# Finer-grained start of the input load, and regrouped accumulating matmuls in the expert up-projection

A Trainium2 kernel in raw Bass, reviewed for correctness before it was run.

## The reference

~~~python
import numpy as np
import jax
import jax.numpy as jnp
def _softmax(x, axis=-1):
    return jax.nn.softmax(x, axis=axis)
def _gelu(x):
    return jax.nn.gelu(x, approximate=True)
def _silu(x):
    return jax.nn.silu(x)
def _sigmoid(x):
    return jax.nn.sigmoid(x)
def _layernorm(x, axis=-1, eps=1e-05):
    m = jnp.mean(x, axis=axis, keepdims=True)
    v = jnp.var(x, axis=axis, keepdims=True)
    return (x - m) / jnp.sqrt(v + eps)
def _scatter_add(tgt, idx, src, axis=0):
    return tgt.at[idx].add(src)
def _segment_sum(src, seg, n):
    return jax.ops.segment_sum(src, seg, n)
kernel_name = 'mk_prb_d1_jaxref_r8_c88366'
def setup_inputs(seed: int=0):
    np.random.seed(seed)
    _w = jnp.asarray
    def _L0_attn_setup():
        import jax, jax.numpy as jnp
        import numpy as np
        import math
        H = 128
        S = 16
        K = 4
        INNER = 2 * H
        BATCH, L = (2, 512)
        def _linrec_combine(c1, c2):
            a1, b1 = c1
            a2, b2 = c2
            return (a1 * a2, a2 * b1 + b2)
        key = jax.random.key(seed)
        ks = jax.random.split(key, 8)
        x = jax.random.normal(ks[0], (BATCH, L, H), dtype=jnp.float32)
        W_in = jax.random.normal(ks[1], (2 * INNER, H), dtype=jnp.float32) * 0.02
        conv_w = jax.random.normal(ks[2], (INNER, 1, K), dtype=jnp.float32) * 0.1
        conv_b = jnp.zeros((INNER,), dtype=jnp.float32)
        W_x = jax.random.normal(ks[3], (2 * S + INNER, INNER), dtype=jnp.float32) * 0.02
        W_dt = jax.random.normal(ks[4], (INNER, INNER), dtype=jnp.float32) * 0.02
        u = jax.random.uniform(ks[5], (INNER,), dtype=jnp.float32)
        b_dt = jnp.exp(u * (math.log(0.1) - math.log(0.001)) + math.log(0.001))
        A_log = jnp.log(jnp.broadcast_to(jnp.arange(1, S + 1, dtype=jnp.float32), (INNER, S)))
        D = jnp.ones((INNER,), dtype=jnp.float32)
        W_out = jax.random.normal(ks[6], (H, INNER), dtype=jnp.float32) * 0.02
        return {'x': x, 'W_in': W_in, 'conv_w': conv_w, 'conv_b': conv_b, 'W_x': W_x, 'W_dt': W_dt, 'b_dt': b_dt, 'A_log': A_log, 'D': D, 'W_out': W_out}
    _L0_attn_in = _L0_attn_setup()
    def _L0_ffn_setup():
        import jax, jax.numpy as jnp
        import numpy as np
        B, S, D = (4, 256, 128)
        E, H, TOP_K = (8, 256, 2)
        key = jax.random.key(seed)
        k_x, k_g, k_w1, k_w2, k_w3 = jax.random.split(key, 5)
        s_d = 1.0 / np.sqrt(D)
        s_h = 1.0 / np.sqrt(H)
        return {'x': jax.random.normal(k_x, (B, S, D), dtype=jnp.float32), 'w_gate': jax.random.normal(k_g, (D, E), dtype=jnp.float32) * s_d, 'w1': jax.random.normal(k_w1, (E, D, H), dtype=jnp.float32) * s_d, 'w3': jax.random.normal(k_w3, (E, D, H), dtype=jnp.float32) * s_d, 'w2': jax.random.normal(k_w2, (E, H, D), dtype=jnp.float32) * s_h}
    _L0_ffn_in = _L0_ffn_setup()
    _d = {'L0_attn_x': _L0_attn_in['x'], 'L0_attn_W_in': _L0_attn_in['W_in'], 'L0_attn_conv_w': _L0_attn_in['conv_w'], 'L0_attn_conv_b': _L0_attn_in['conv_b'], 'L0_attn_W_x': _L0_attn_in['W_x'], 'L0_attn_W_dt': _L0_attn_in['W_dt'], 'L0_attn_b_dt': _L0_attn_in['b_dt'], 'L0_attn_A_log': _L0_attn_in['A_log'], 'L0_attn_D': _L0_attn_in['D'], 'L0_attn_W_out': _L0_attn_in['W_out'], 'L0_ffn_w_gate': _L0_ffn_in['w_gate'], 'L0_ffn_w1': _L0_ffn_in['w1'], 'L0_ffn_w3': _L0_ffn_in['w3'], 'L0_ffn_w2': _L0_ffn_in['w2']}
    _x0 = _d['L0_attn_x']
    _d['L0_attn_x'] = jax.random.normal(jax.random.fold_in(jax.random.key(seed), 1), (32, 256, 128), dtype=_x0.dtype)
    del _x0
    return _d
def reference(L0_attn_x, L0_attn_W_in, L0_attn_conv_w, L0_attn_conv_b, L0_attn_W_x, L0_attn_W_dt, L0_attn_b_dt, L0_attn_A_log, L0_attn_D, L0_attn_W_out, L0_ffn_w_gate, L0_ffn_w1, L0_ffn_w3, L0_ffn_w2):
    def _L0_attn_ref(x, W_in, conv_w, conv_b, W_x, W_dt, b_dt, A_log, D, W_out):
        import jax, jax.numpy as jnp
        import numpy as np
        import math
        H = 128
        S = 16
        K = 4
        INNER = 2 * H
        BATCH, L = (2, 512)
        def _linrec_combine(c1, c2):
            a1, b1 = c1
            a2, b2 = c2
            return (a1 * a2, a2 * b1 + b2)
        xz = jnp.einsum('blh,ih->bli', x, W_in)
        x_proj, z = jnp.split(xz, 2, axis=-1)
        xc = jnp.transpose(x_proj, (0, 2, 1))
        xc = jax.lax.conv_general_dilated(xc, conv_w, window_strides=(1,), padding=[(K - 1, 0)], dimension_numbers=('NCH', 'OIH', 'NCH'), feature_group_count=INNER)
        xc = xc + conv_b[None, :, None]
        x_conv = jax.nn.silu(jnp.transpose(xc, (0, 2, 1)))
        x_ssm = jnp.einsum('bli,oi->blo', x_conv, W_x)
        Bm = x_ssm[..., :S]
        Cm = x_ssm[..., S:2 * S]
        dt_in = x_ssm[..., 2 * S:]
        dt = jax.nn.softplus(jnp.einsum('bli,oi->blo', dt_in, W_dt) + b_dt)
        alpha = jax.nn.sigmoid(dt * 0.1)
        B_gate = jax.nn.sigmoid(jnp.mean(Bm, axis=-1, keepdims=True))
        gated = (1.0 - alpha) * B_gate * x_conv
        alpha_c = jnp.clip(alpha, 0.01, 0.99)
        _, h = jax.lax.associative_scan(_linrec_combine, (alpha_c, gated), axis=1)
        C_gate = jax.nn.sigmoid(jnp.mean(Cm, axis=-1, keepdims=True))
        y = h * C_gate + D * x_conv
        y = y * jax.nn.silu(z)
        out = jnp.einsum('bli,hi->blh', y, W_out)
        return out
    def _L0_ffn_ref(x, w_gate, w1, w3, w2):
        import jax, jax.numpy as jnp
        import numpy as np
        B, S, D = (4, 256, 128)
        E, H, TOP_K = (8, 256, 2)
        bsz, seq_len, embed_dim = x.shape
        xt = x.reshape(-1, embed_dim)
        T = xt.shape[0]
        logits = xt @ w_gate
        top_logits, sel = jax.lax.top_k(logits, TOP_K)
        probs = jax.nn.softmax(top_logits, axis=-1).astype(x.dtype)
        h = jax.nn.silu(jnp.einsum('td,edh->eth', xt, w1)) * jnp.einsum('td,edh->eth', xt, w3)
        y = jnp.einsum('eth,ehd->etd', h, w2)
        t_idx = jnp.arange(T)
        yk = y[sel.T, t_idx[None, :], :]
        out = jnp.einsum('ktd,tk->td', yk, probs)
        return out.reshape(bsz, seq_len, embed_dim)
    x = L0_attn_x
    xn = _layernorm(x, axis=-1)
    x = x + _L0_attn_ref(xn, L0_attn_W_in, L0_attn_conv_w, L0_attn_conv_b, L0_attn_W_x, L0_attn_W_dt, L0_attn_b_dt, L0_attn_A_log, L0_attn_D, L0_attn_W_out) + _L0_ffn_ref(xn, L0_ffn_w_gate, L0_ffn_w1, L0_ffn_w3, L0_ffn_w2)
    return x
_drawn_inputs = setup_inputs
def setup_inputs(seed=0):
    import zlib
    import numpy as np
    out = dict(_drawn_inputs(seed))
    spreads = {'L0_attn_conv_b': (0.0, 0.8), 'L0_attn_D': (1.0, 0.6)}
    factors = {'L0_attn_W_in': 8.0,
     'L0_attn_conv_w': 8.0,
     'L0_attn_W_x': 8.0,
     'L0_attn_W_dt': 8.0,
     'L0_attn_b_dt': 8.0,
     'L0_attn_W_out': 8.0}
    for name, (base, spread) in spreads.items():
        noise = np.random.default_rng([zlib.crc32(name.encode()), seed]).standard_normal(out[name].shape)
        drawn = base * np.exp(spread * noise) if base else spread * noise
        out[name] = jnp.asarray(drawn.astype(out[name].dtype))
    for name, factor in factors.items():
        out[name] = (out[name] * factor).astype(out[name].dtype)
    return out
~~~

## The kernel before

This version passed the check below.

Parts that the change does not touch are left out, as marked.

~~~python
import concourse.bass as bass
from concourse import mybir
from contextlib import ExitStack
F32 = mybir.dt.float32
F32R = mybir.dt.float32r
I32 = mybir.dt.int32
U32 = mybir.dt.uint32
ALU = mybir.AluOpType
ACT = mybir.ActivationFunctionType
AX_X = mybir.AxisListType.X
P = 128
BATCH, SEQ, D = 32, 256, 128
TOKENS = BATCH * SEQ
TILES = TOKENS // P
GROUP = 512
GROUPS = TOKENS // GROUP
GT = GROUP // P
SPG = GROUP // SEQ
INNER, STATE, TAPS = 256, 16, 4
HALVES = INNER // P
EXPERTS, HID, TOP_K = 8, 256, 2
SLOTS = 512
PAIRS = TOKENS * TOP_K
MOE_TILES = (PAIRS + EXPERTS * (SLOTS - 1)) // SLOTS
EPS = 1e-5
QUARTERS = 4
FILLED = 16 * 2 * GT
QT = TILES // QUARTERS
ROW = D + EXPERTS
STEPS_A = 7
EXP_CAP = 40.0
SLOT3 = 3
REGION = TOKENS + SLOTS
CHUNKS = ((0, 1), (1, 2), (3, 1))
SETUP_AT = (5, 7, 9)
GATHERS = (0, 1, 2, 6, 7, 3, 4, 5)
EARLY = (6, 7)
STORES = (0, 1, 2, 3, 4, 6, 5, 7)
CHAIN = 7
def block_kernel(nc, x, W_in, conv_w, conv_b, W_x, W_dt, b_dt, A_log, D_skip, W_out,
                 w_gate, w1, w3, w2, out):
    xs_dram = nc.dram_tensor("moe_in", (EXPERTS * REGION, ROW), F32, kind="Internal").ap()
    ys_dram = nc.dram_tensor("moe_out", (MOE_TILES * SLOTS, D), F32, kind="Internal").ap()
    ctx = ExitStack()
    with ctx:
        def sb(name, shape, dt=F32):
            return ctx.enter_context(nc.sbuf_tensor(name, shape, dt))
        def pb(name):
            return ctx.enter_context(nc.psum_tensor(name, [P, 2 * GROUP], F32))
        def sem(name):
            return ctx.enter_context(nc.semaphore(name))
        xacc = sb("xacc", [P, TILES, D])
        xnT = sb("xnT", [P, TOKENS])
        xn = sb("xn", [P, TILES * ROW])
# ... lines 55 to 87 left out
        thg = sb("thg", [P, SLOT3, 2, GROUP])
        whi = sb("whi", [P, 2, 2 * HID], F32R)
        wlo = sb("wlo", [P, 2, 2 * HID], F32R)
        xhi = sb("xhi", [P, 2, SLOTS], F32R)
        xlo = sb("xlo", [P, 2, SLOTS], F32R)
        def in_xn(at, n):
            return xn[:, at:at + n]
        w13 = [in_xn(512 * b, 512) for b in range(2)]
        w2b = [in_xn(1024 + 256 * b, 256) for b in range(2)]
# ... lines 97 to 118 left out
        nti = flat(al[:, :, :])[:, 904:912]
        reg0 = flat(al[:, :, :])[:, 912:920]
        eid_f = flat(al[:, :, :])[:, 920:920 + MOE_TILES]
        row_f = flat(al[:, :, :])[:, 960:960 + MOE_TILES]
        skip = flat(al[:, :, :])[:, 1000:1008]
        pad_f = flat(al[:, :, :])[:, 1008:1016]
        move = flat(al[:, :, :])[:, 1016:1024]
        st = flat(gbuf[:, :, :])[:, 0:QT * 6].rearrange("p (j s) -> p j s", s=6)
        mv = flat(gbuf[:, :, :])[:, 128:128 + QT * 2].rearrange("p (j s) -> p j s", s=2)
        var = flat(gbuf[:, :, :])[:, 192:192 + QT]
        std = flat(gbuf[:, :, :])[:, 224:224 + QT]
        rst = flat(gbuf[:, :, :])[:, 256:256 + QT]
        nrt = flat(gbuf[:, :, :])[:, 288:288 + QT]
        def je(t):
            return t.rearrange("p (j e) -> p j e", e=EXPERTS)
        L = je(hbuf[:, 0, :])
        L2 = je(hbuf[:, 1, :])
        oh1 = je(ybuf[:, 0, :])
        oh2 = je(ybuf[:, 1, :])
        msk = je(y2[:, 0, :])
        tmp = je(y2[:, 1, :])
        tot = je(sz[:, 2, 0, :])
        inc = je(sz[:, 2, 1, :])
        m1 = gbuf[:, 1, 0:64]
        m2 = gbuf[:, 1, 64:128]
        c1 = gbuf[:, 1, 128:192]
        sf = gbuf[:, 1, 192:320].rearrange("p (k j) -> p k j", k=TOP_K)
        dlt = gbuf[:, 1, 320:384]
        den = gbuf[:, 1, 384:448]
        prob = flat(xc[:, 2, :, :])[:, 936:936 + 64]
        cmp_m = flat(xc[:, 2, :, :])[:, 0:EXPERTS * 16].rearrange("p (e m) -> p e m", e=EXPERTS)
        cmp_t = flat(xc[:, 2, :, :])[:, 128:128 + MOE_TILES * EXPERTS].rearrange("p (t e) -> p t e", e=EXPERTS)
        cmp_s = flat(xc[:, 2, :, :])[:, 512:512 + MOE_TILES * EXPERTS].rearrange("p (t e) -> p t e", e=EXPERTS)
        tail = flat(xc[:, 2, :, :])[:, 896:896 + MOE_TILES]
        PA, PB, PC, PD = pb("PA"), pb("PB"), pb("PC"), pb("PD")
        s_x = [sem(f"s_x_{q}") for q in range(QUARTERS)]
        s_wg = sem("s_wg")
        s_wld = sem("s_wld")
        s_zrow = sem("s_zrow")
        s_fill = sem("s_fill")
        s_cst = sem("s_cst")
        s_wtp = sem("s_wtp")
        s_wcp = sem("s_wcp")
        s_dve = sem("s_dve")
        s_var = sem("s_var")
        s_std = sem("s_std")
        s_xn = sem("s_xn")
        s_xt = sem("s_xt")
        s_xnT = sem("s_xnT")
        s_lg = sem("s_lg")
        s_lcp = sem("s_lcp")
        s_msk = sem("s_msk")
        s_rk = sem("s_rk")
        s_dlt = sem("s_dlt")
        s_edl = sem("s_edl")
        s_slot = sem("s_slot")
        s_eid = sem("s_eid")
        s_back = sem("s_back")
        s_scat = sem("s_scat")
        s_xp = sem("s_xp")
        s_z = sem("s_z")
        s_tap0 = sem("s_tap0")
        s_taps = sem("s_taps")
        s_cv = sem("s_cv")
        s_xc = sem("s_xc")
        s_sz = sem("s_sz")
        s_u = sem("s_u")
        s_g = sem("s_g")
        s_abs = sem("s_abs")
        s_exp = sem("s_exp")
        s_ln = sem("s_ln")
        s_dt = sem("s_dt")
        s_th = sem("s_th")
# ... lines 192 to 201 left out
        s_whi = sem("s_whi")
        s_wlo = sem("s_wlo")
        s_T = sem("s_T")
        s_xhi = sem("s_xhi")
        s_xlo = sem("s_xlo")
        s_h1 = sem("s_h1")
        s_h3 = sem("s_h3")
        s_sil = sem("s_sil")
        s_hid = sem("s_hid")
        s_y = sem("s_y")
        s_yc = sem("s_yc")
        s_pe = sem("s_pe")
        s_ps = sem("s_ps")
        s_got = [sem(f"s_got_{k}") for k in range(GROUPS // 2)]
        s_store = sem("s_store")
        x_q = x.rearrange("b l d -> (b l) d").rearrange("(q j p) d -> q p j d", q=QUARTERS, p=P)
        out_t = out.rearrange("b l d -> (b l) d").rearrange("(j p) d -> p j d", p=P)
        ys_tile = ys_dram.rearrange("(t j p) d -> p t j d", p=P, j=GT)
        ctx.enter_context(nc.allow_non_contiguous_dma(reason="three vectors of 256 elements"))
        block = ctx.enter_context(nc.Block())
        def mixer(eng, step, first, last):
            def whole(g):
                step(g, g % SLOT3, g + 1 < GROUPS, 0 <= g < GROUPS, 1 <= g <= GROUPS, g >= 2)
            start = max(first, 2)
            for g in range(first, min(start, last)):
                whole(g)
            turns = max(min(last, GROUPS - 1) - start, 0) // SLOT3
            if turns:
                with eng.Fori(0, turns) as i:
                    for k in range(SLOT3):
                        step(i * SLOT3 + (start + k), (start + k) % SLOT3, True, True, True, True)
            for g in range(start + turns * SLOT3, last):
                whole(g)
        @block.sync
        def _(sp):
            for q in range(QUARTERS):
                sp.dma_start(xacc[:, q * QT:(q + 1) * QT, :], x_q[q]).then_inc(s_x[q], 16)
                if q == 0:
                    sp.dma_start(wg[:, :], w_gate).then_inc(s_wg, 16)
            sp.dma_start(win_raw, W_in.rearrange("(a p) h -> p a h", p=P)).then_inc(s_wld, 16)
            sp.dma_start(wdt_raw, W_dt.rearrange("(a p) k -> p a k", p=P)).then_inc(s_wld, 16)
            sp.dma_start(wx_raw, W_x[2 * STATE:, :].rearrange("(a p) i -> p a i", p=P)).then_inc(s_wld, 16)
            sp.dma_start(wxB, W_x[0:STATE, :]).then_inc(s_wld, 16)
            sp.dma_start(wxC, W_x[STATE:2 * STATE, :]).then_inc(s_wld, 16)
            sp.dma_start(wo_raw, W_out).then_inc(s_wld, 16)
            sp.dma_start(cw[:, :, :], conv_w.rearrange("(c p) o k -> p c (o k)", p=P)).then_inc(s_wld, 16)
            sp.dma_start(cb[:, :], conv_b.rearrange("(c p) -> p c", p=P)).then_inc(s_wld, 16)
            sp.dma_start(bdt[:, :], b_dt.rearrange("(c p) -> p c", p=P)).then_inc(s_wld, 16)
            sp.dma_start(dsk[:, :], D_skip.rearrange("(c p) -> p c", p=P)).then_inc(s_wld, 16)
            def entry(table, t, last):
                at = slice(t, t + 1) if isinstance(t, int) else bass.ds(t, 1)
                return sp.value_load(table[0:1, at], min_val=0, max_val=last)
            def load_up(t, b, first):
                e = entry(eid_i, t, EXPERTS - 1)
                row = entry(src_i, t, EXPERTS * REGION - SLOTS)
                if not first:
                    sp.wait_ge(s_whi, t - 1)
                    sp.wait_ge(s_wlo, t - 1)
                dst = w13[b].rearrange("p (a h) -> p a h", a=2)
                sp.dma_start(dst[:, 0, :], w1[bass.ds(e, 1)].rearrange("e d h -> d (e h)")).then_inc(s_w13[b], 16)
                sp.dma_start(dst[:, 1, :], w3[bass.ds(e, 1)].rearrange("e d h -> d (e h)")).then_inc(s_w13[b], 16)
                if not first:
                    sp.wait_ge(s_T, t - 1)
                    sp.wait_ge(s_pe, t - 1)
                sp.dma_start(xs[b],
                             xs_dram[bass.ds(row, SLOTS), :].rearrange("(j p) d -> p j d", p=P)).then_inc(s_xs[b], 16)
            def load_down(t, b, first):
                e = entry(eid_i, t, EXPERTS - 1)
                if not first:
                    sp.wait_ge(s_y, t - 1)
                sp.dma_start(w2b[b].rearrange("p (o k d) -> p o k d", o=1, k=HALVES),
                             w2[bass.ds(e, 1)].rearrange("e (k p) d -> p e k d", p=P)).then_inc(s_w2[b], 16)
            def store(t, b):
                sp.wait_ge(s_yc, t + 1)
                dst = ys_tile[:, t:t + 1] if isinstance(t, int) else ys_tile[:, bass.ds(t, 1)]
                sp.dma_start(dst, yo[b].rearrange("p (o j d) -> p o j d", o=1, j=GT)).then_inc(s_ys[b], 16)
            sp.wait_ge(s_eid, 1)
            sp.wait_ge(s_zrow, 1)
            for e in range(EXPERTS):
                row = entry(pad_i, e, EXPERTS * REGION - SLOTS)
                sp.dma_start(xs_dram[bass.ds(row, SLOTS), :].rearrange("(j p) d -> p j d", p=P),
                             zrow[:, :, :].broadcast_to([P, GT, ROW])).then_inc(s_fill, 16)
            sp.wait_ge(s_fill, 16 * EXPERTS)
            sp.wait_ge(s_scat, 16 * TOP_K * TILES)
            load_up(0, 0, True)
            load_down(0, 0, True)
            load_up(1, 1, True)
            load_down(1, 1, True)
            load_up(2, 0, False)
            load_up(3, 1, False)
# ... lines 292 to 307 left out
            for k in STORES:
                sp.wait_ge(s_add, 2 * k + 3)
                sp.wait_ge(s_got[k], FILLED * TOP_K)
                at = slice(2 * k * GT, (2 * k + 2) * GT)
                sp.dma_start(out_t[:, at], xacc[:, at]).then_inc(s_store, 16)
            sp.wait_ge(s_store, 16 * (GROUPS // 2))
        @block.gpsimd
        def _(gp):
# ... lines 316 to 319 left out
            gp.memset(ones64, 1.0).then_inc(s_cst, 1)
            gp.iota(iot[:, 0:128], [[0, EXPERTS], [SLOTS, 16]], base=0, channel_multiplier=0).then_inc(s_cst, 1)
            gp.iota(iot[:, 128:128 + EXPERTS], [[-1, EXPERTS]], base=EXPERTS, channel_multiplier=0).then_inc(s_cst, 1)
            gp.iota(iot[:, 256:256 + MOE_TILES], [[1, MOE_TILES]], base=0, channel_multiplier=0).then_inc(s_cst, 1)
# ... lines 324 to 329 left out
            for n, (q0, qn) in enumerate(CHUNKS):
                gp.wait_ge(s_slot, n + 1)
                for j in range(q0 * QT, (q0 + qn) * QT):
                    for k in range(TOP_K):
                        gp.indirect_dma_start(xs_dram, bass.IndirectOffsetOnAxis(ap=slot_u[:, k, j:j + 1], axis=0),
                                              xn_row[:, j, :], None).then_inc(s_scat, 16)
            def step(t, n, b, more):
                gp.wait_ge(s_whi, t + 1)
                if not (isinstance(t, int) and t < 2):
                    gp.wait_ge(s_h3, t - 1)
                gp.tensor_tensor(wlo[:, b, :], w13[b], whi[:, b, :].bitcast(F32), ALU.subtract).then_inc(s_wlo, 1)
            step(0, 0, 0, True)
            step(1, 0, 1, True)
            with gp.Fori(0, (MOE_TILES - 3) // 2) as i:
                step(i * 2 + 2, i + 1, 0, True)
                step(i * 2 + 3, i + 1, 1, True)
            step(MOE_TILES - 1, 0, 0, False)
            gp.wait_ge(s_ys[0], 16 * ((MOE_TILES + 1) // 2))
            gp.wait_ge(s_ys[1], 16 * (MOE_TILES // 2))
            def gather(k, c):
# ... lines 350 to 353 left out
                for tile in range(2 * k * GT, 2 * (k + 1) * GT):
                    gp.indirect_dma_start(
                        xacc[:, tile, :], None, ys_dram,
                        bass.IndirectOffsetOnAxis(ap=back_u[:, c, tile:tile + 1], axis=0),
                        compute_op=ALU.add).then_inc(s_got[k], 16)
# ... lines 359 to 364 left out
        def _(pe):
            def setup(r):
                if r == 0:
# ... lines 368 to 370 left out
                    for kb in range(2):
                        for ob in range(2):
                            at = 512 + kb * 256 + ob * 128
                            last = pe.transpose(PB[:, at:at + P], wdt_raw[:, ob, kb * P:(kb + 1) * P], ident[:, :])
                elif r == 1:
                    pe.wait_ge(s_wcp, 2)
                    for ib in range(2):
                        pe.transpose(PB[:, ib * P:(ib + 1) * P], wo_raw[:, ib * P:(ib + 1) * P], ident[:, :])
                    for n, rows in enumerate((wxB, wxC)):
                        for ib in range(2):
                            at = 512 + (n * 2 + ib) * P
                            last = pe.matmul(PB[:, at:at + P], rows[:, ib * P:(ib + 1) * P], inv16, start=True, stop=True)
                else:
                    pe.wait_ge(s_wcp, 4)
                    for ib in range(2):
# ... lines 386 to 391 left out
            def logits(g):
                pe.wait_ge(s_xnT, g + 1)
                q = g * GT // QT
                if q >= 2:
                    pe.wait_ge(s_lcp, q - 1)
                for j in range(GT * g, GT * g + GT):
                    at = (q + 1) % 2 * 512 + j * EXPERTS
                    last = pe.matmul(PC[:, at:at + EXPERTS], xnT[:, j * P:(j + 1) * P],
                                     wg[:, :], start=True, stop=True)
                last.then_inc(s_lg, 1)
            def ranks(n):
                q0, qn = CHUNKS[n]
                pe.wait_ge(s_msk, n + 1)
                m = msk[:, q0 * QT:(q0 + qn) * QT, :].rearrange("p j e -> p (j e)")
                at, to = q0 * QT * EXPERTS, (q0 + qn) * QT * EXPERTS
                pe.matmul(PD[:, at:to], tri, m, start=True, stop=True).then_inc(s_rk, 1)
                pe.matmul(PD[:, 512 + at:512 + to], ones_pp, m, start=True, stop=True).then_inc(s_rk, 1)
            def mix(g, slot, a, b, c, d):
                static = isinstance(g, int)
                if a:
                    src = xnT[:, bass.ds(g * GROUP + GROUP, GROUP)] if not static else \
                        xnT[:, (g + 1) * GROUP:(g + 2) * GROUP]
                    if not (static and g + 1 < 1):
                        pe.wait_ge(s_taps, g + 1)
                    for c_ in range(HALVES):
                        last = pe.matmul(PA[:, c_ * GROUP:(c_ + 1) * GROUP], WinT[:, c_ * P:(c_ + 1) * P], src,
                                         start=True, stop=True)
                    last.then_inc(s_xp, 1)
                if d:
                    pe.wait_ge(s_y2, g - 1)
                    if b:
                        pe.wait_ge(s_sz, g + 1)
                    else:
                        pe.wait_ge(s_add, g - 1)
                    for j in range(GT):
# ... lines 427 to 430 left out
                if b:
                    pe.wait_ge(s_xc, g + 1)
                    if not (static and g < 1):
                        pe.wait_ge(s_dt, g)
                    else:
                        pe.wait_ge(s_lcp, QUARTERS)
                    for c_ in range(HALVES):
# ... lines 438 to 441 left out
                if a:
                    if not (static and g + 1 < 1):
                        pe.wait_ge(s_sz, g + 1)
                    if d:
                        pe.wait_ge(s_add, g)
                    for c_ in range(HALVES):
                        last = pe.matmul(PB[:, c_ * GROUP:(c_ + 1) * GROUP],
                                         WinT[:, INNER + c_ * P:INNER + (c_ + 1) * P], src, start=True, stop=True)
                    last.then_inc(s_z, 1)
                if b:
                    if not (static and g < 1):
                        pe.wait_ge(s_thg, g)
                    else:
                        pe.wait_ge(s_slot, len(CHUNKS))
                    for n in range(2):
# ... lines 457 to 460 left out
            for g in range(GROUPS):
                pe.wait_ge(s_xn, g + 1)
                if g >= 2:
                    pe.wait_ge(s_xnT, g - 1)
                for j in range(GT):
                    t = g * GT + j
                    at = (g % 2) * 512 + j * P
                    last = pe.transpose(PA[:, at:at + P], xn_row[:, t, 0:D], ident[:, :])
                last.then_inc(s_xt, 1)
                if g * GT % QT:
                    logits(g - 1)
                if (g + 1) * GT % QT == 0:
                    logits(g)
                if g in SETUP_AT:
                    setup(SETUP_AT.index(g))
                for n, (q0, qn) in enumerate(CHUNKS):
                    if g == min(q0 + qn + 1, QUARTERS) * QT // GT - 1:
                        if n == len(CHUNKS) - 1:
                            pe.wait_ge(s_xnT, GROUPS)
                            pe.wait_ge(s_wcp, 8)
                            mixer(pe, mix, -1, 0)
                        ranks(n)
            pe.sem_inc(s_out, 1)
            mixer(pe, mix, 0, STEPS_A)
            def transp(t, n, b, first):
                pe.wait_ge(s_xs[b], n * 16 + 16)
                if not first:
                    pe.wait_ge(s_xhi, t)
                    pe.wait_ge(s_xlo, t)
                for j in range(GT):
                    last = pe.transpose(PD[:, j * P:(j + 1) * P], xs[b][:, j, 0:D], ident[:, :])
                last.then_inc(s_T, 1)
            def up(t, b, first):
                pe.wait_ge(s_wlo, t + 1)
                pe.wait_ge(s_xhi, t + 1)
                for m, (ps, free, done) in enumerate(((PA, s_sil, s_h1), (PB, s_hid, s_h3))):
                    if not first:
                        pe.wait_ge(free, t)
                    for c_ in range(HALVES):
                        at = m * HID + c_ * P
                        o = ps[:, c_ * SLOTS:(c_ + 1) * SLOTS]
                        pe.matmul(o, whi[:, b, at:at + P], xhi[:, b, :], start=True, stop=False)
                        pe.matmul(o, wlo[:, b, at:at + P], xhi[:, b, :], start=False, stop=False)
                        pe.wait_ge(s_xlo, t + 1)
                        last = pe.matmul(o, whi[:, b, at:at + P], xlo[:, b, :], start=False, stop=True)
                    last.then_inc(done, 1)
            def down(t, n, b, first):
                pe.wait_ge(s_hid, t + 1)
                pe.wait_ge(s_w2[b], n * 16 + 16)
                if not first:
                    pe.wait_ge(s_yc, t)
                for j in range(GT):
                    for k in range(HALVES):
                        last = pe.matmul(PD[:, 512 + j * D:512 + (j + 1) * D],
                                         hid[b][:, k * SLOTS + j * P:k * SLOTS + (j + 1) * P],
                                         w2b[b][:, k * D:(k + 1) * D], start=(k == 0), stop=(k == 1))
                last.then_inc(s_y, 1)
            pe.wait_ge(s_thg, STEPS_A)
            pe.wait_ge(s_taps, STEPS_A + 1)
            pe.wait_ge(s_sz, STEPS_A + 1)
            pe.wait_ge(s_add, STEPS_A - 1)
            transp(0, 0, 0, True)
            up(0, 0, True)
            transp(1, 0, 1, False)
            up(1, 1, False)
            transp(2, 1, 0, False)
            down(0, 0, 0, True)
            with pe.Fori(0, (MOE_TILES - 3) // 2) as i:
                up(i * 2 + 2, 0, False)
                transp(i * 2 + 3, i + 1, 1, False)
                down(i * 2 + 1, i, 1, False)
                up(i * 2 + 3, 1, False)
                transp(i * 2 + 4, i + 2, 0, False)
                down(i * 2 + 2, i + 1, 0, False)
            t = MOE_TILES - 1
            up(t, 0, False)
            down(t - 1, (t - 1) // 2, 1, False)
            down(t, t // 2, 0, False)
            pe.wait_ge(s_sil, MOE_TILES)
            pe.wait_ge(s_hid, MOE_TILES)
            pe.wait_ge(s_yc, MOE_TILES)
            mixer(pe, mix, STEPS_A, GROUPS + 2)
        @block.scalar
        def _(act):
            act.preload_act_table_set("sqrt_and_others")
            def setup(r):
# ... lines 547 to 550 left out
                elif r == 1:
                    act.activation(WoT[:, :, :], PB[:, 0:256].rearrange("p (a b) -> p a b", a=2), ACT.Copy,
                                   scale=-0.125).then_inc(s_wcp, 1)
                    act.activation(WgB[:, :, :], PB[:, 512:1024].rearrange("p (a b) -> p a b", a=4),
                                   ACT.Copy).then_inc(s_wcp, 1)
                else:
                    act.activation(Wc[:, :, :], PB[:, 0:512].rearrange("p (a b) -> p a b", a=2),
                                   ACT.Copy).then_inc(s_wcp, 1)
# ... lines 559 to 561 left out
            def softmax_exp(n):
                q0, qn = CHUNKS[n]
                J = slice(q0 * QT, (q0 + qn) * QT)
# ... lines 565 to 579 left out
            def mix(g, slot, a, b, c, d):
# ... lines 581 to 584 left out
                if a:
                    act.wait_ge(s_xp, g + 2)
                    if not (static and g + 1 < 1):
                        act.wait_ge(s_xc, g + 1)
                    for c_ in range(HALVES):
# ... lines 590 to 592 left out
                if c:
                    act.wait_ge(s_dt, g)
                    if not (static and g < 2):
                        act.wait_ge(s_ch, g * CHAIN - 2 * CHAIN + 1)
                    for c_ in range(HALVES):
# ... lines 598 to 600 left out
                    act.wait_ge(s_th, g)
                    if not (static and g < 2):
                        act.wait_ge(s_ch, g * CHAIN - 2 * CHAIN + 5)
                    act.activation(al[:, :, :], th[:, :, :], ACT.Copy, bias=0.5, scale=0.5).then_inc(s_al, 1)
                if b:
                    act.preload_act_table_set("natural_log_exp_and_others")
                    act.wait_ge(s_u, g + 1)
                    if not (static and g < 1):
                        act.wait_ge(s_th, g)
                    for c_ in range(HALVES):
# ... lines 611 to 634 left out
            def round_w(t, n, b, first):
                act.wait_ge(s_w13[b], n * 32 + 32)
                if not first:
                    act.wait_ge(s_h3, t - 1)
                act.activation(whi[:, b, :], w13[b], ACT.Copy).then_inc(s_whi, 1)
            def round_x(t, b):
                act.wait_ge(s_T, t + 1)
                act.activation(xhi[:, b, :], PD[:, 0:512], ACT.Copy).then_inc(s_xhi, 1)
            def gate(t, first):
                act.wait_ge(s_h1, t + 1)
                if not first:
                    act.wait_ge(s_hid, t)
                act.activation(sil, PA[:, :], ACT.Silu).then_inc(s_sil, 1)
            def tile_step(t, n, b, more):
                if more:
                    round_w(t + 1, n + b, 1 - b, False)
                gate(t, False)
                if more:
                    round_x(t + 1, 1 - b)
            round_w(0, 0, 0, True)
            round_x(0, 0)
            round_w(1, 0, 1, True)
            gate(0, True)
            round_x(1, 1)
            round_w(2, 1, 0, False)
            gate(1, False)
            round_x(2, 0)
            round_w(3, 1, 1, False)
            gate(2, False)
            round_x(3, 1)
            with act.Fori(0, (MOE_TILES - 5) // 2) as i:
                tile_step(i * 2 + 3, i + 1, 1, True)
                tile_step(i * 2 + 4, i + 2, 0, True)
            t = MOE_TILES - 2
            tile_step(t, t // 2, 1, True)
            tile_step(t + 1, (t + 1) // 2, 0, False)
            mixer(act, mix, STEPS_A, GROUPS + 2)
        @block.vector
        def _(ve):
            count = [0]
            def link(ins):
                count[0] += 1
                ins.then_inc(s_dve, 1)
                ve.wait_ge(s_dve, count[0])
            ve.memset(zrow[:, :, :], 0.0).then_inc(s_zrow, 1)
            ve.sem_inc(s_add, 1)
            def statistics(q):
                ve.wait_ge(s_x[q], 16)
                for j in range(QT):
                    last = ve.bn_stats(st[:, j, :], xacc[:, q * QT + j, :])
                link(last)
                for j in range(QT):
                    last = ve.bn_aggr(mv[:, j, :], st[:, j, :])
                link(last)
                ve.tensor_scalar(var, mv[:, :, 1], EPS, None, ALU.add).then_inc(s_var, 1)
                ve.wait_ge(s_var, q + 1)
                ve.wait_ge(s_std, q + 1)
                link(ve.reciprocal(rst, std))
                link(ve.tensor_tensor(nrt, rst, rst, ALU.mult))
                link(ve.tensor_tensor(nrt, nrt, var, ALU.mult))
                link(ve.tensor_scalar(nrt, nrt, -0.5, 1.5, ALU.mult, ALU.add))
                link(ve.tensor_tensor(rst, rst, nrt, ALU.mult))
            def scale(q):
                for j in range(QT):
                    t = q * QT + j
                    last = ve.tensor_scalar(xn_row[:, t, 0:D], xacc[:, t, :], mv[:, j, 0:1], rst[:, j:j + 1],
                                            ALU.subtract, ALU.mult)
                    if j % GT == GT - 1:
                        last.then_inc(s_xn, 1)
                ve.wait_ge(s_xn, (q + 1) * QT // GT)
            def norm(q):
                statistics(q)
                scale(q)
            def pick(logit, best, oh, t_, c_, shape):
                rev_b = rev.unsqueeze(1).broadcast_to(shape)
                link(ve.reduce_max(best, logit, AX_X))
                link(ve.tensor_tensor(t_, logit, best.unsqueeze(2).broadcast_to(shape), ALU.is_equal))
                link(ve.tensor_tensor(t_, t_, rev_b, ALU.mult))
                link(ve.reduce_max(c_, t_, AX_X))
                link(ve.tensor_tensor(oh, rev_b, c_.unsqueeze(2).broadcast_to(shape), ALU.is_equal))
            def take_logits(q):
                ve.wait_ge(s_lg, (q + 1) * QT // GT)
                at, Q = (q + 1) % 2 * 512, slice(q * QT, (q + 1) * QT)
                ve.tensor_copy(L[:, Q, :], je(PC[:, at:at + 512])[:, Q, :]).then_inc(s_lcp, 1)
            def chunk(n):
                q0, qn = CHUNKS[n]
                return q0 * QT, qn * QT, slice(q0 * QT, (q0 + qn) * QT)
            def choose(n):
                j0, jn, J = chunk(n)
                shape = [P, jn, EXPERTS]
                ve.wait_ge(s_lcp, (j0 + jn) // QT)
                pick(L[:, J, :], m1[:, J], oh1[:, J, :], tmp[:, J, :], c1[:, J], shape)
                link(ve.scalar_tensor_tensor(L2[:, J, :], oh1[:, J, :], -3.0e38, L[:, J, :], ALU.mult, ALU.add))
# ... lines 728 to 730 left out
            def place(n):
# ... lines 732 to 735 left out
                for e in range(EXPERTS):
                    before = inc[:, j0 - 1, e:e + 1] if j0 else 0.0
                    last = ve.tensor_tensor_scan(inc[:, J, e], ones64[:, 0:jn], tot[:, J, e], before, ALU.mult, ALU.add)
                link(last)
# ... lines 740 to 753 left out
            def chain(g, slot, part):
# ... lines 755 to 776 left out
                elif part == 3:
                    after(5)
                    step(ve.scalar_tensor_tensor(ybuf[:, :, :], gates[:, 1:2, :].broadcast_to([P, HALVES, GROUP]), 1.0,
                                                 hbuf[:, :, :], ALU.add, ALU.mult))
                else:
                    after(6)
                    for c_ in range(HALVES):
# ... lines 784 to 795 left out
            def tap(g, j, c_):
                if c_ == 0:
                    if j == 1:
                        ve.wait_ge(s_tap0, g + 2)
                    else:
                        ve.wait_ge(s_cv, g * 2 + j + 1)
                a_v = acc[:, c_, :].rearrange("p (s l) -> p s l", s=SPG)[:, :, j:SEQ]
# ... lines 803 to 805 left out
                if c_ == HALVES - 1:
                    ins.then_inc(s_taps if j == TAPS - 1 else s_cv, 1)
            def add_out(g):
                static = isinstance(g, int)
                ve.wait_ge(s_out, g)
                if static and (g - 2) // 2 in EARLY:
                    ve.wait_ge(s_got[(g - 2) // 2], FILLED * TOP_K)
                at = bass.ds(g * GT - 2 * GT, GT) if not static else slice((g - 2) * GT, (g - 1) * GT)
                ve.tensor_tensor(xacc[:, at, :], PB[:, 0:GROUP].rearrange("p (j d) -> p j d", j=GT),
                                 xacc[:, at, :], ALU.add).then_inc(s_add, 1)
            def mix(g, slot, a, b, c, d):
                if a:
# ... lines 818 to 875 left out
            te = [P, MOE_TILES, EXPERTS]
            link(ve.tensor_scalar(skip, nte, -float(SLOTS), float(REGION), ALU.mult, ALU.add))
            link(ve.tensor_tensor(cmp_t, nti.unsqueeze(1).broadcast_to(te), tix.unsqueeze(2).broadcast_to(te),
                                  ALU.is_le))
            link(ve.reduce_sum(eid_f, cmp_t, AX_X))
            link(ve.tensor_tensor(cmp_s, cmp_t, skip.unsqueeze(1).broadcast_to(te), ALU.mult))
            link(ve.reduce_sum(row_f, cmp_s, AX_X))
            link(ve.scalar_tensor_tensor(row_f, tix, float(SLOTS), row_f, ALU.mult, ALU.add))
            link(ve.tensor_scalar(tail, row_f, float(EXPERTS * REGION), None, ALU.is_lt))
            link(ve.tensor_tensor(row_f, row_f, tail, ALU.mult))
# ... lines 886 to 894 left out
            link(ve.tensor_tensor(move, nti, nte, ALU.subtract))
            link(ve.scalar_tensor_tensor(move, move, float(SLOTS), reg0, ALU.mult, ALU.subtract))
            for k, oh in enumerate((oh1, oh2)):
                link(ve.tensor_tensor(L2, oh, move.unsqueeze(1).broadcast_to([P, TILES, EXPERTS]), ALU.mult))
# ... lines 899 to 906 left out
            def low(t, b, first):
                ve.wait_ge(s_xhi, t + 1)
                if not first:
                    ve.wait_ge(s_h3, t - 1)
                ve.tensor_tensor(xlo[:, b, :], PD[:, 0:512], xhi[:, b, :].bitcast(F32), ALU.subtract).then_inc(s_xlo, 1)
            def glu(t, b, first):
                ve.wait_ge(s_h3, t + 1)
# ... lines 914 to 917 left out
            def own_p(t, n, b):
                ve.wait_ge(s_xs[b], n * 16 + 16)
                if not (isinstance(t, int) and t == 0):
                    ve.wait_ge(s_ps, t)
                at = slice(t, t + 1) if isinstance(t, int) else bass.ds(t, 1)
                ve.tensor_tensor(slot_pe[:, :, :], xs[b][:, :, D:ROW],
                                 tile_oh[:, at, :].broadcast_to([P, GT, EXPERTS]), ALU.mult).then_inc(s_pe, 1)
            def sum_p(t, b):
                ve.wait_ge(s_pe, t + 1)
                if not (isinstance(t, int) and t < 2):
                    ve.wait_ge(s_yc, t - 1)
                ve.reduce_sum(slot_p[:, b, :], slot_pe[:, :, :], AX_X).then_inc(s_ps, 1)
# ... lines 930 to 937 left out
            def tile_step_v(t, n, b, early=False, last=False):
                glu(t, b, early)
                if not last:
                    low(t + 1, 1 - b, early and t == 0)
                    own_p(t + 1, n + b, 1 - b)
                if not (early and t == 0):
                    scale_y(t - 1, n + b - 1, 1 - b, early or (isinstance(t, int) and t < 3))
                if not last:
# ... lines 946 to 963 left out
_INS = ['L0_attn_x', 'L0_attn_W_in', 'L0_attn_conv_w', 'L0_attn_conv_b', 'L0_attn_W_x', 'L0_attn_W_dt',
        'L0_attn_b_dt', 'L0_attn_A_log', 'L0_attn_D', 'L0_attn_W_out', 'L0_ffn_w_gate', 'L0_ffn_w1',
        'L0_ffn_w3', 'L0_ffn_w2']
_OUTS = [((BATCH, SEQ, D), 'float32')]
def kernel(**inputs):
# ... lines 969 to 974 left out
    for name in _INS:
        a = _np.ascontiguousarray(inputs[name])
        arrays[f"in_{name}_dram"] = a
        args.append(nc.dram_tensor(f"in_{name}_dram", a.shape, _mybir.dt.from_np(a.dtype), kind="ExternalInput").ap())
    for i, (shape, dtype) in enumerate(_OUTS):
        dt = _mybir.dt.from_np(_np.dtype(dtype))
        args.append(nc.dram_tensor(f"out_{i}_dram", shape, dt, kind="ExternalOutput").ap())
# ... lines 982 to 985 left out
~~~

## The change

The first quarter of `x` is loaded by two DMAs of eight token tiles each, with a new semaphore `s_x0` for the first half. The vector engine can then begin `bn_stats` before the whole quarter has landed. In the expert up-projection, the matmuls that need only `xhi` are issued for both output halves before the tensor engine waits for `xlo`. The two `xlo` matmuls close the sums afterwards, so more tensor work covers the time in which the vector engine forms the low part.

~~~diff
--- before.py
+++ after.py
@@ -151,8 +151,9 @@
         cmp_s = flat(xc[:, 2, :, :])[:, 512:512 + MOE_TILES * EXPERTS].rearrange("p (t e) -> p t e", e=EXPERTS)
         tail = flat(xc[:, 2, :, :])[:, 896:896 + MOE_TILES]
         PA, PB, PC, PD = pb("PA"), pb("PB"), pb("PC"), pb("PD")
         s_x = [sem(f"s_x_{q}") for q in range(QUARTERS)]
+        s_x0 = sem("s_x0")
         s_wg = sem("s_wg")
         s_wld = sem("s_wld")
         s_zrow = sem("s_zrow")
         s_fill = sem("s_fill")
@@ -234,9 +235,13 @@
                 whole(g)
         @block.sync
         def _(sp):
             for q in range(QUARTERS):
-                sp.dma_start(xacc[:, q * QT:(q + 1) * QT, :], x_q[q]).then_inc(s_x[q], 16)
+                if q == 0:
+                    sp.dma_start(xacc[:, 0:QT // 2, :], x_q[q][:, 0:QT // 2]).then_inc(s_x0, 16)
+                    sp.dma_start(xacc[:, QT // 2:QT, :], x_q[q][:, QT // 2:QT]).then_inc(s_x[q], 16)
+                else:
+                    sp.dma_start(xacc[:, q * QT:(q + 1) * QT, :], x_q[q]).then_inc(s_x[q], 16)
                 if q == 0:
                     sp.dma_start(wg[:, :], w_gate).then_inc(s_wg, 16)
             sp.dma_start(win_raw, W_in.rearrange("(a p) h -> p a h", p=P)).then_inc(s_wld, 16)
             sp.dma_start(wdt_raw, W_dt.rearrange("(a p) k -> p a k", p=P)).then_inc(s_wld, 16)
@@ -495,15 +500,16 @@
                 pe.wait_ge(s_xhi, t + 1)
                 for m, (ps, free, done) in enumerate(((PA, s_sil, s_h1), (PB, s_hid, s_h3))):
                     if not first:
                         pe.wait_ge(free, t)
-                    for c_ in range(HALVES):
-                        at = m * HID + c_ * P
-                        o = ps[:, c_ * SLOTS:(c_ + 1) * SLOTS]
-                        pe.matmul(o, whi[:, b, at:at + P], xhi[:, b, :], start=True, stop=False)
-                        pe.matmul(o, wlo[:, b, at:at + P], xhi[:, b, :], start=False, stop=False)
-                        pe.wait_ge(s_xlo, t + 1)
-                        last = pe.matmul(o, whi[:, b, at:at + P], xlo[:, b, :], start=False, stop=True)
+                    out_c = [ps[:, c_ * SLOTS:(c_ + 1) * SLOTS] for c_ in range(HALVES)]
+                    w_c = [slice(m * HID + c_ * P, m * HID + (c_ + 1) * P) for c_ in range(HALVES)]
+                    for o, at in zip(out_c, w_c):
+                        pe.matmul(o, whi[:, b, at], xhi[:, b, :], start=True, stop=False)
+                        pe.matmul(o, wlo[:, b, at], xhi[:, b, :], start=False, stop=False)
+                    pe.wait_ge(s_xlo, t + 1)
+                    for o, at in zip(out_c, w_c):
+                        last = pe.matmul(o, whi[:, b, at], xlo[:, b, :], start=False, stop=True)
                     last.then_inc(done, 1)
             def down(t, n, b, first):
                 pe.wait_ge(s_hid, t + 1)
                 pe.wait_ge(s_w2[b], n * 16 + 16)
@@ -678,10 +684,12 @@
                 ve.wait_ge(s_dve, count[0])
             ve.memset(zrow[:, :, :], 0.0).then_inc(s_zrow, 1)
             ve.sem_inc(s_add, 1)
             def statistics(q):
-                ve.wait_ge(s_x[q], 16)
+                ve.wait_ge(s_x[q] if q else s_x0, 16)
                 for j in range(QT):
+                    if q == 0 and j == QT // 2:
+                        ve.wait_ge(s_x[q], 16)
                     last = ve.bn_stats(st[:, j, :], xacc[:, q * QT + j, :])
                 link(last)
                 for j in range(QT):
                     last = ve.bn_aggr(mv[:, j, :], st[:, j, :])
~~~

## The check

The check is the build for the chip, then a run in the instruction-level simulator with its race detector on. The run must end, and the outputs must be finite and agree with the reference within bounds. The ways it can end:

A. it passes
B. a data race: two accesses to the same memory (SBUF, PSUM or DRAM) that nothing orders, a PSUM bank conflict among them
C. a semaphore race: a wait that different increments can meet, or an increment or clear that is not ordered with a wait and can change what the wait sees
D. deadlock or hang: instructions wait on each other for ever, whether the build finds the cycle, the simulator stops, or the run times out
E. NaN or inf turns up in an output or on the way
F. wrong values: finite, but they differ from the reference by more than the check allows
G. a read of memory that was never written or still holds another tile's data, or an access out of bounds
H. the build refuses the kernel: no space, an operand or instruction that the hardware rules do not allow, or a check of the builder such as low-precision accumulation
I. the chip stops the program with an error

## The review, before the run

**PSUM accumulation in `up` (the riskiest edit).** Two sums are now open at once: `start=True` runs for c_=0, then for c_=1, and only then come the closing `xlo` matmuls. The Trainium skill's PSUM page says a starting matmul clears the written-bits over its whole 2 KiB bank, so two open sums in one bank would lose the first.
- `pb` allocates `[P, 2 * GROUP]` fp32, which is 4 KiB, or two banks. Four such tensors fill the eight banks exactly.
- `ps[:, c_ * SLOTS:(c_ + 1) * SLOTS]` with SLOTS = 512 is one full bank per half. The second start cannot touch the first sum.
- Each bank still receives whi·xhi, wlo·xhi, whi·xlo in that order, so the arithmetic is unchanged.

**Earlier write to the second bank.** The c_=1 matmul used to follow the `s_xlo` wait and now precedes it for PA, so that wait must not have been protecting bank 1.
- In steady state `pe.wait_ge(free, t)` stands before all writes. For PA it is `s_sil`, raised by `act.activation(sil, PA[:, :], ACT.Silu)`, which reads both banks in one instruction.
- For t=0 the guard is `pe.wait_ge(s_taps, STEPS_A + 1)`, which is 8. The mixer made projections for groups 0 to 7, and the last tap increments only at `c_ == HALVES - 1`, so both halves are drained.
- PB writes still follow the m=0 wait on `s_xlo`. They also follow `s_hid >= t`, or the `s_sz` (8) and `s_add` (6) waits before tile 0. `s_add` reaches 6 as one initial increment plus steps 2 to 6.

**Operands in `up`.** `wlo` and `xhi` are awaited at the top. Both `xlo` matmuls follow `pe.wait_ge(s_xlo, t + 1)`, once per m. The slices `m * HID + c_ * P` to `m * HID + (c_ + 1) * P` equal the old `at:at + P`, the largest end being 512.

**Completion and reuse.** `last` is the c_=1 `xlo` matmul, the final tensor instruction of that m, so `s_h1` and `s_h3` still rise once per tile after everything in the bank pair. Rewrites of `whi`, `wlo` and `xlo` wait on `s_h3 >= t-1`, which covers the last reader, `up(t-2)`. `xhi` is rewritten after `s_T`, and `transp(t)` follows `up(t-2)` in tensor order.

**Deadlock.** `low(t)` needs `s_xhi` and `s_h3 >= t-1`, and nothing from `up(t)`. Moving the wait past two matmuls adds no dependency. The `s_xlo` wait for m=0 still precedes the `s_hid` wait for m=1.

**The split load.** QT is 64/4 = 16, so the halves are tiles 0–7 and 8–15, disjoint and together complete. Source and destination are both [128, 8, 128].
- Each DMA has its own semaphore: `s_x0` reaches 16 from one DMA and `s_x[0]` reaches 16 from the other. Completions of two in-flight DMAs cannot be mixed in one count.
- `statistics(0)` waits for `s_x0` before j=0 and for `s_x[q]` at j=8, before reading tile 8. Quarters 1 to 3 keep the old wait.
- The vector engine has waited on both before `scale(0)` reads all 16 tiles. Later accumulation and stores are ordered behind vector semaphores such as `s_add`, so they inherit both waits.
- The second half still lands while the first is read, on other bytes. Other quarters already did this.
- `link` counts are untouched, since the new wait increments nothing. The kernel stays near 80 semaphores.

**Least trusted place.** An omitted line might use `s_x[0]` alone to mean the whole first quarter. The visible consumers are only in `statistics`, and the scalar and tensor engines start on that data from `s_var` or `s_xn`, so this is unlikely.

Chances: A 95%, B 2%, C 0.5%, D 0.5%, E 0.2%, F 0.8%, G 0.5%, H 0.4%, I 0.1%.

Forecast: A.

## The result

The version passed the check.

## Which parts matter

Each of these was run through the same check:

- the change without its part at lines 238 to 238 (from `sp.dma_start(xacc[:, q * QT:(q + 1) * QT, :], x_q[q]).then_inc(s_x[q],`) of the kernel before: deadlocked ("DeadlockException: Deadlock detected! / simulate(): machine quiescent with 61 timeline(s) still parked — deadlock: /   core 0 I-1435: parked on DeviceAcquire { device: Engine { engine: PE, component: WAIT_STAGE }, role: OTHER, parts: DeviceParts { mask: 65535, mode: 0 } }")
- the change without its part at lines 499 to 505 (from `for c_ in range(HALVES):`) of the kernel before: passed the check
- the change without its part at lines 682 to 684 (from `ve.wait_ge(s_x[q], 16)`) of the kernel before: passed the check

## Why

**Two open sums per tensor in `up`.** Both `start=True` matmuls are now issued before either closing `xlo` matmul. The Trainium skill's page "PSUM — Partial Sum Buffer" says a starting matmul clears the written-bits of its whole 2 KiB bank, in the quadrants it writes. What keeps the sums apart is size. `pb` makes `[P, 2 * GROUP]` fp32, two banks, and each slice `ps[:, c_ * SLOTS:(c_ + 1) * SLOTS]` with SLOTS = 512 fills exactly one. The second start therefore clears bits only in the other bank.

With SLOTS = 256 packed into one bank, the second start would clear the first half's bits. Its `xlo` matmul would then overwrite the sum instead of adding to it (not run). Each bank still receives whi·xhi, wlo·xhi, whi·xlo in the old order, so the arithmetic is unchanged.

**The moved wait.** For PA, the two c_=1 matmuls now precede `pe.wait_ge(s_xlo, t + 1)`. They read only `whi`, `wlo` and `xhi`, which are covered by `s_wlo` and `s_xhi` at the top of `up`; `whi` is covered because `wlo` is formed from it.

Overwriting PA's second bank is guarded by `s_sil`, raised by one activation that reads all of `PA[:, :]`. For the first tile the guard is `pe.wait_ge(s_taps, STEPS_A + 1)`. For PB the `s_xlo` wait was already met during PA, so only the order of the matmuls changes. Had the wait been placed after the second loop, the tensor engine could have read `xlo` before `low` wrote it (not run).

`last` is the c_=1 `xlo` matmul, so `s_h1` and `s_h3` still rise once per tile, after all of that tensor's products.

The run that kept the old matmul loop passed as well. This edit is therefore not needed for the pass, and no run shows what breaks it.

**The split load.** QT = 16, so slices `0:QT // 2` and `QT // 2:QT` are tiles 0–7 and 8–15, disjoint and complete. The vector engine waits for `s_x0` before tile 0 and for `s_x[q]` at j = 8.

The new semaphore and its producer must come together. In the run without the part at line 238, the sync engine's one load of that quarter raises only `s_x[q]`. In vector order, `ve.wait_ge(s_x[q] if q else s_x0, 16)` precedes every `bn_stats` and `scale(0)`, and no instruction anywhere raises `s_x0`. That wait starves; it is not a cycle. The tensor engine's transposes wait on `s_xn`, raised in `scale`, so they stop too. The report names a parked PE instruction, which fits a downstream waiter; its exact wait is not settled.

**What stays open.** The run without the part at lines 682 to 684 also passed. There the vector engine waited only for the second half's `s_x[0]`, yet read tiles 0–7 and raised no race. So the check does not show that the `s_x0` wait is needed for ordering.

A possible reason is that both DMAs come from one queue and both span 128 partitions. By the Trainium skill's page "DMA: Bandwidth & Descriptors", each would use 16 engines, and an engine's semaphore write lands after that engine's earlier writes. Whether the detector follows this rule is not shown. The version as changed does not depend on it, since it waits for both full counts.

## On a chip

The one-bank-per-half layout and the wait for each DMA's full count of 16 agree with what the two pages named above state for trn2. Whether the earlier statistics start or the regrouped matmuls save time on a chip rests on nothing shown.

## The review in hindsight

The forecast of A was right. The deciding step was the size count: "`pb` allocates `[P, 2 * GROUP]` fp32, which is 4 KiB, or two banks", followed by the observation that each half is one full bank. That closes the route by which two open sums in one bank would have corrupted each other on a chip without any error. The second useful step was asking whether the old `s_xlo` wait had been protecting PA's second bank, and naming `s_sil` and `s_taps` as the real guards.

On the load, it correctly relied on a separate semaphore for each half. It did not ask how far each new wait is needed. The runs show an asymmetry: a wait on `s_x0` without its DMA increment deadlocks, while the split without the new wait still passed the check. This does not weaken the forecast, because the version waits for both.

The place it trusted least, an omitted consumer of `s_x[0]`, gave no trouble. The run in which the vector engine waits on `s_x[0]` alone also passed.

## What to carry to other kernels

When accumulating matmuls are regrouped so that several sums are open at once, find the 2 KiB bank and the 32-partition quadrants in which each output slice lies, because a starting matmul clears the written-bits of its whole bank in the quadrants it writes. When a wait is moved later, find what else it guarded, and name the semaphore that now guards each early write. When a load is split and given a new semaphore, check that the increment and the wait arrive together; a wait with no increment starves everything downstream. A passing run without a wait does not by itself show why the ordering held.
